# A change to a kernel

A Trainium2 kernel in raw Bass. Each change is traced through the code before it is run; then its result is given, and at the end why.

## The inputs

The reference program's inputs, by name, type and shape:

~~~text
x: float32 [16, 56, 128]
ctx_1024: float32 [16, 1500, 128]
mask_BxSxS2_ik1: int32 [16, 56, 1500]
g_xattn: float32 [2]
g_ffn: float32 [2]
L0_xattn_Wq: float32 [128, 128]
L0_xattn_bq: float32 [128]
L0_xattn_Wk: float32 [128, 128]
L0_xattn_bk: float32 [128]
L0_xattn_Wv: float32 [128, 128]
L0_xattn_bv: float32 [128]
L0_xattn_Wo: float32 [128, 128]
L0_xattn_bo: float32 [128]
L0_ffn_gate_w: float32 [128, 8]
L0_ffn_w1: float32 [8, 128, 512]
L0_ffn_b1: float32 [8, 512]
L0_ffn_w2: float32 [8, 512, 128]
L0_ffn_b2: float32 [8, 128]
L1_xattn_wq_kernel: float32 [128, 128]
L1_xattn_wq_bias: float32 [128]
L1_xattn_wk_kernel: float32 [128, 128]
L1_xattn_wk_bias: float32 [128]
L1_xattn_wv_kernel: float32 [128, 128]
L1_xattn_wv_bias: float32 [128]
L1_xattn_wo_kernel: float32 [128, 128]
L1_xattn_wo_bias: float32 [128]
L1_ffn_gate_W: float32 [128, 8]
L1_ffn_W1: float32 [8, 128, 64]
L1_ffn_b1: float32 [8, 64]
L1_ffn_W2: float32 [8, 64, 128]
L1_ffn_b2: float32 [8, 128]
L1_ffn_Ws1: float32 [128, 64]
L1_ffn_bs1: float32 [64]
L1_ffn_Ws2: float32 [64, 128]
L1_ffn_bs2: float32 [128]
L1_ffn_route_scale: float32 []
~~~

## The kernel

This version passes the check below. Parts that the changes do not touch are left out, as marked.

~~~python
from contextlib import ExitStack
import concourse.bass as bass
from concourse import mybir
ALU = mybir.AluOpType
ACT = mybir.ActivationFunctionType
AX = mybir.AxisListType
F32 = mybir.dt.float32
F16 = mybir.dt.float16
I32 = mybir.dt.int32
LAYERS = 2
B, S, D, S2 = 16, 56, 128, 1500
H = 16
HD = D // H
PAIRS = H // 2
PR = 2 * HD
G = B // 2
T = 2 * S
NB = LAYERS * B
KT, KP = 12, 125
CH, CW = 3, 500
KPC = CW // KP
KW = 128
VW = PR + 2
# ... lines 24 to 32 left out
NMAX = CH * PAIRS
MAXES_PER_KT = NMAX // KT
E_LAG = 3
AV_LAG = E_LAG + 2
# ... lines 37 to 41 left out
E1, F1 = 8, 64
NE = 8
COLS = {}
_at = 0
for _name, _n in (("wk0", D), ("wq0", D), ("wq1", D), ("wv0", D), ("wk1", D), ("wv1", D),
                  ("bk0", 1), ("bk1", 1), ("gate0", NE), ("gate1", NE), ("b1_0", E0 * F0C),
                  ("b1_1", E1 * F1 // 128), ("ws1", F1)):
# ... lines 49 to 52 left out
def has_k(s):
    return -1 <= s <= NB - 2
def has_v(s):
    return 0 <= s <= NB - 1
def has_m(s):
    return 0 <= s <= NB - 1
def has_q(s):
    return s % 2 == 1 and -1 <= s <= NB - 3
def has_a(s):
    return s % 2 == 1 and 3 <= s <= NB + 1
def has_f(s):
    return s % 2 == 0 and 4 <= s <= NB + 2
def has_end(s):
    return s % 2 == 1 and 5 <= s <= NB + 3
def has_mask(s):
    return s == 4 or s % 2 == 0 and B <= s <= NB - 4
def sums_last(s):
    return s == NB + 1
def ends(s):
    return s == NB + 3
def is_batch(n):
    return 0 <= n < NB
# ... lines 75 to 78 left out
def kv_uses(s):
    uses = []
    if has_k(s):
        uses += [(2, "k0", 1), (4, "k1", 1), (6, "k2", 1)]
    if has_v(s):
        first = 7 if has_f(s) else 8
        uses += [(first, "v0", 1), (first + 1, "v1", 1), (10, "v2", 1)]
    return uses
def f_uses(s):
    ct = [(1, "ct", 1)] * has_m(s - 1)
    uses, layer0 = [], layer_of(s - 3) == 0
# ... lines 90 to 112 stand in the diff
    return [(1, u[1]) for u in uses(s - 1) if u[0] == KT - 1 and not is_mid(s - 1, u[1])]
def experts_of(l, i):
    if l == 0:
        return 2 * i, 2 * i + 1
    e = 4 * (i // 2) + i % 2
    return e, e + 2
def raw_columns(e):
    return slice(F0C * 128 * (e % 7), F0C * 128 * (e % 7 + 1))
def gelu_parts(s):
    return 0 if not has_f(s) else 4 if layer_of(s - 3) == 0 else 2
def columns_of(e):
    return slice(D * (e % 4), D * (e % 4 + 1))
def before(uses, s, freed=False):
    return sum(u[2] if freed else 1 for t in range(-1, s) for u in uses(t))
def upto(uses, s, name, freed=False):
    n = before(uses, s, freed)
    for u in uses(s):
        n += u[2] if freed else 1
        if u[1] == name:
            return n
    raise KeyError((s, name))
def links(s):
# ... lines 135 to 143 left out
    if has_f(s):
        n += 6 + 3 * (layer_of(s - 3) == 1)
    if ends(s):
        n += 4
    return n
def pool_links(s):
# ... lines 150 to 156 left out
    if has_end(s) and not ends(s):
# ... lines 158 to 161 left out
def b_total(n, c):
    return sum(96 if layer_of(t) == 0 else 80 if opens_layer(t) and c == CH - 1 else 64 for t in range(n + 1))
def q_total(n):
    return sum(96 if layer_of(t) == 0 else 64 if opens_layer(t) else 48 for t in range(n + 1))
def qexp_total(n):
    return sum(32 if layer_of(t) == 0 else 16 for t in range(n % 2, n + 1, 2))
# ... lines 168 to 172 left out
STEPS = range(-1, NB + 4)
# ... lines 174 to 176 left out
def build(nc, x, ctxT, mask, wpack, bqrow, bcast, wo, bvc, w1_0, w2_0, b2_0, w1_1, w2_1, b2_1, ws2, bs1, out):
    with ExitStack() as ctx:
        def sb(name, shape, dt=F32):
            return ctx.enter_context(nc.sbuf_tensor(name, shape, dt))
        def ps(name, shape):
            return ctx.enter_context(nc.psum_tensor(name, shape, F32))
        def sem(name):
            return ctx.enter_context(nc.semaphore(name))
# ... lines 185 to 190 left out
        gains = sb("gains", [128, 4])
        tbo = sb("tbo", [T, LAYERS, D])
# ... lines 193 to 197 left out
        w1b = sb("w1b", [128, E1, F1])
        w2b = sb("w2b", [128, E1 // 2, D])
        ws2b = sb("ws2b", [F1, D])
        bs1b = sb("bs1b", [F1, 1])
        b2x = sb("b2x", [NE + 1, LAYERS, D])
# ... lines 203 to 232 left out
        stf, mvf = sb("stf", [T, 6]), sb("mvf", [T, 2])
        veq, rsq, rkq = sb("veq", [T, 1]), sb("rsq", [T, 1]), sb("rkq", [T, 1])
        vef, rsf = sb("vef", [T, 1]), sb("rsf", [T, 1])
        xnq = sb("xnq", [T, D])
        xnqT = sb("xnqT", [128, T])
        keepT = sb("keepT", [1, T])
        qhi = sb("qhi", [128, 2, 2, S], F16)
        qlo = sb("qlo", [128, 2, 2, S], F16)
        head_of = sb("head_of", [128, LAYERS, 2])
        mx = sb("mx", [T, 2, CH, PAIRS])
        m8 = sb("m8", [T, PAIRS])
        cc = sb("cc", [T, 2, 2, HP], F16)
        ct = sb("ct", [2 * PAIRS, T], F16)
# ... lines 246 to 252 stand in the diff
        lg = sb("lg", [T, NE])
        lmax, lneg = sb("lmax", [T, 1]), sb("lneg", [T, 1])
        ge = sb("ge", [T, NE])
        g1, g2 = sb("g1", [T, NE]), sb("g2", [T, NE])
        gp = sb("gp", [T, NE])
        top, rest = sb("top", [T, 8]), sb("rest", [T, NE])
        gsp = sb("gsp", [T, NE])
        gden, grd = sb("gden", [T, 1]), sb("grd", [T, 1])
        gate = sb("gate", [T, NE + 1])
        gateT = sb("gateT", [NE + 1, T])
        HR = sb("HR", [128, E0 * F0C, T])
        w1raw = HR[:, :, :].rearrange("p c t -> p (c t)")
        ysc = sb("ysc", [T, 2, 4, D])
        acc = sb("acc", [T, 2, D])
        pMX = ps("pMX", [128, 3, 512])
# ... lines 268 to 270 left out
        pF = ps("pF", [128, 512])
# ... lines 272 to 291 left out
        qexp_in = [sem("qexp_in0"), sem("qexp_in1")]
        shift_in = sem("shift_in")
        mask_done, masksum_done, keep_done = sem("mask_done"), sem("masksum_done"), sem("keep_done")
        maskop_done = sem("maskop_done")
        khi_done, klo_done = sem("khi_done"), sem("klo_done")
        kv_ready, kv_free = sem("kv_ready"), sem("kv_free")
        mx_ready, max_done = sem("mx_ready"), sem("max_done")
        cc_ready = sem("cc_ready")
# ... lines 300 to 305 stand in the diff
        logit_done, gexp_done, gate_done = sem("logit_done"), sem("gexp_done"), sem("gate_done")
        ysum_done = sem("ysum_done")
        gelu_done = sem("gelu_done")
        w1_hi, w1_split = sem("w1_hi"), sem("w1_split")
        x_done = sem("x_done")
        dve_link, pool_link = sem("dve_link"), sem("pool_link")
        stored = sem("stored")
        passed = sem("passed")
# ... lines 314 to 316 left out
        def groups(f):
            return lambda s: sum(f(t) for t in range(-1, s))
        q_count, a_count, f_count, end_count = groups(has_q), groups(has_a), groups(has_f), groups(has_end)
        gelu_count = groups(gelu_parts)
# ... lines 321 to 337 left out
        def _(sp):
# ... lines 339 to 391 left out
            def step(st):
                s = st.s
                if has_m(s - 1):
                    sp.wait_ge(f_free, st.at(lambda s: upto(f_uses, s, "ct", True)))
                    apart(sp)
                    for h in range(2):
# ... lines 398 to 402 left out
                        sp.dma_start(to.rearrange("r p j q -> r (p j q)"), ct[PAIRS * h:PAIRS * (h + 1), :]
# ... lines 404 to 421 left out
                if s <= NB - 3:
# ... lines 423 to 428 left out
                if has_k(s):
                    key_chunk(st, 1, 0)
                    if has_q(s) and s >= 0:
                        sp.wait_ge(f_free, st.at(lambda s: upto(f_uses, s, "q", True)))
                        apart(sp)
                    if s >= 1:
                        sp.wait_ge(mx_ready, st.at(lambda s: NMAX * s))
# ... lines 436 to 455 left out
        def _(pool):
# ... lines 457 to 476 left out
            def links_before(s):
                return sum(pool_links(t) for t in range(-1, s))
            def low_part(st, c):
# ... lines 480 to 482 left out
                pool.wait_ge(kv_free, st.at(lambda s: upto(kv_uses, s, f"k{c}", True)))
# ... lines 484 to 503 left out
            def step(st):
                s = st.s
                linked = [0]
                def link(ins):
                    linked[0] += 1
                    ins.then_inc(pool_link, 1)
                    pool.wait_ge(pool_link, links_before(s) + linked[0])
                if has_q(s):
                    pool.wait_ge(statq_done, q_count(s) + 1)
                    apart(pool)
                    link(nc.gpsimd.tensor_scalar(veq[:, :], mvq[:, 1:2], EPS, None, ALU.add))
                    link(nc.gpsimd.tensor_tensor(rsq[:, :], veq[:, :], mhalf[:, :], ALU.pow))
# ... lines 516 to 518 left out
                    link(nc.gpsimd.tensor_tensor(rkq[:, :], rsq[:, :], keep[:, :], ALU.mult))
                    if s >= 1:
                        pool.wait_ge(f_ready, upto(f_uses, s - 2, "qT"))
                        apart(pool)
                    nc.gpsimd.tensor_scalar(xnq[:, :], xg((s + 1) // 2), mvq[:, 0:1], rkq[:, :],
                                            ALU.subtract, ALU.mult).then_inc(xnq_done, 1)
# ... lines 525 to 530 left out
                if is_batch(s - 2):
                    l = layer_of(s - 2)
                    pool.wait_ge(f_free, upto(f_uses, s, "sum", True))
                    apart(pool)
                    if s >= 4:
                        pool.wait_ge(f_ready, upto(f_uses, s - 2 + (s + 1) % 2, "y"))
                        apart(pool)
                    link(nc.gpsimd.tensor_tensor(OM[:, s % 2, :], OM[:, s % 2, :], rden[:, :], ALU.mult))
                    nc.gpsimd.tensor_tensor(ON[:, :, s % 2, :], OM[:, s % 2, :].rearrange("p (r q) -> p r q", r=2),
                                            bvE[:, l, :].unsqueeze(2).broadcast_to([128, 2, S]),
                                            ALU.add).then_inc(on_done, 1)
                mask_part(st, 2)
                low_part(st, 2)
                expert_low(st, 2)
                expert_low(st, 3)
                if has_a(s):
                    pool.wait_ge(statf_done, a_count(s) + 1)
                    apart(pool)
                    link(nc.gpsimd.tensor_scalar(vef[:, :], mvf[:, 1:2], EPS, None, ALU.add))
                    link(nc.gpsimd.tensor_tensor(rsf[:, :], vef[:, :], mhalf[:, :], ALU.pow))
# ... lines 551 to 564 stand in the diff
                    nc.gpsimd.tensor_tensor(acc[:, 1, :], ysc[:, 0, 0, :], ysc[:, 0, 1, :], ALU.add).then_inc(ysum_done, 1)
                    pool.wait_ge(ysum_done, end_count(s) + 1)
# ... lines 567 to 573 stand in the diff
                    pool.wait_ge(mask_in, 16 * (maskraw_count(s) + 1))
                    apart(pool)
                    nc.gpsimd.tensor_scalar(maskraw[:, :], maskin[:, :], 0, -BIG, ALU.is_equal, ALU.mult
                                            ).then_inc(mask_done, 1)
                assert linked[0] == pool_links(s), (s, linked[0], pool_links(s))
                if s <= NB - 3:
                    for c in range(CH):
                        cols = slice(c * CW, (c + 1) * CW)
                        if c == 0:
                            pool.wait_ge(c_in, st.at(lambda s: 16 * (s + 2)))
                            apart(pool)
                        if s >= 0:
                            pool.wait_ge(kv_ready, st.at(lambda s: upto(kv_uses, s, f"v{c}")))
# ... lines 587 to 593 left out
        def _(act):
# ... lines 595 to 610 left out
            def early_loads(s, kt):
                if s == -1 and kt == 5:
                    act.wait_ge(f_free, upto(f_uses, s, "q", True))
# ... lines 614 to 629 left out
                if s == 0 and kt == 8:
                    act.dma_start(b2x[0:NE, 0, :], b2_0).then_inc(f_in, 16)
                    act.dma_start(b2x[:, 1, :], b2_1).then_inc(f_in, 16)
                    act.dma_start(ws2b[:, :], ws2).then_inc(f_in, 16)
                    act.dma_start(bs1b[:, :], bs1).then_inc(f_in, 16)
                if s == 0 and kt == 11:
                    act.wait_ge(bc_in, 16)
                    nc.scalar.activation(gains[:, :], bc[:, GX:GX + 4], ACT.Tanh).then_inc(init_a, 1)
            def exps(st, kt, h):
                back, tile = tile_at(kt, E_LAG)
                if not is_batch(st.s - back):
                    return
                slot = tile % RING
                act.wait_ge(st_ready, st.at(lambda s: 2 * (KT * (s - back) + tile) + h + 1))
                if h == 0 and (st.s > back or tile >= RING):
                    act.wait_ge(av_done, st.at(lambda s: KT * (s - back) + tile - RING + 1))
                nc.scalar.activation(P[0:KP, slot, h * 4 * T:(h + 1) * 4 * T], pST[0:KP, h, 0:4 * T], ACT.Exp,
                                     scale=EXP_SCALE).then_inc(exp_done, 1)
            def gelus(s):
                act.wait_ge(f_free, upto(f_uses, s, "h7", True) if layer_of(s - 3) == 0 else upto(f_uses, s - 1, "h1", True))
                if layer_of(s - 3) == 0:
                    for part in range(4):
                        two = HR[:, 2 * F0C * part:2 * F0C * (part + 1), :]
                        nc.scalar.activation(two, two, ACT.Gelu).then_inc(gelu_done, 1)
                else:
                    nc.scalar.activation(HR[:, 0:4, :], HR[:, 0:4, :], ACT.Gelu).then_inc(gelu_done, 1)
                    nc.scalar.activation(HR[0:F1, 4, :], HR[0:F1, 4, :], ACT.Gelu).then_inc(gelu_done, 1)
            def step(st):
                s = st.s
                def evacuate(kt):
                    for use in [u[1] for u in kv_uses(s) if u[0] == kt]:
                        c = int(use[1])
                        act.wait_ge(kv_ready, st.at(lambda s: upto(kv_uses, s, use)))
# ... lines 663 to 675 left out
                for kt in range(KT):
                    side_by_side = has_m(s) and layer_of(s) == 0
                    if has_f(s) and kt == 10:
# ... lines 679 to 681 left out
                    if not side_by_side and not (has_f(s) and kt == 10):
                        evacuate(kt)
                    exps(st, kt, 1)
                    if side_by_side and not (has_f(s) and kt == 10):
# ... lines 686 to 694 left out
                    if kt == 11 and has_a(s):
                        act.wait_ge(logit_done, st.at(lambda s: a_count(s) + 1))
                        if layer_of(s - 2) == 0:
                            nc.scalar.activation(ge[:, :], lg[:, :], ACT.Exp, bias=lneg[:, :], scale=1.0
                                                 ).then_inc(gexp_done, 1)
                        else:
                            nc.scalar.activation(ge[:, :], lg[:, :], ACT.Exp, scale=-1.0).then_inc(gexp_done, 1)
                    if kt == 9 and has_f(s) and not sums_last(s + 1):
                        gelus(s)
                    if kt == 3 and sums_last(s):
# ... lines 705 to 707 left out
        def _(dve):
# ... lines 709 to 713 left out
            nc.vector.memset(b2x[:, 0, :], 0.0).then_inc(init_w, 1)
# ... lines 715 to 721 left out
            def scaled(name, width):
                a = COLS[name][0]
                return nc.vector.tensor_scalar(W[:, a:a + width], W[:, a:a + width], QK_SCALE, None, ALU.mult)
# ... lines 725 to 741 left out
            def key_bias():
                dve.wait_ge(bias_in, 16 * 5)
                nc.vector.tensor_scalar(bkp[:, :], bkp[:, :], QK_SCALE, None, ALU.mult).then_inc(init_b, 1)
# ... lines 745 to 752 left out
            def masks():
# ... lines 754 to 756 left out
                for k, (a, b) in enumerate(((0, HD), (HD, PR), (PR, PR + 1), (PR + 1, VW))):
                    nc.vector.tensor_reduce(rowmask[:, k:k + 1], ig[:, :, a:b], AX.XY, ALU.add).then_inc(init_l, 1)
                dve.wait_ge(init_l, 5)
                nc.vector.tensor_tensor(headmask[:, :], rowmask[:, 0:2], rowmask[:, 2:4], ALU.add).then_inc(init_l, 1)
            def output_biases():
# ... lines 762 to 764 left out
                for l in range(LAYERS):
                    nc.vector.tensor_scalar(tbo[:, l, :], bc[0:T, BO + l * D:BO + (l + 1) * D], gains[0:T, l:l + 1], None,
                                            ALU.mult).then_inc(init_l, 1)
                dve.wait_ge(init_l, 8)
            def links_before(s):
                return sum(links(t) for t in range(-1, s))
            def step(st):
                s = st.s
                linked = [0]
                def link(ins, alone=False):
                    linked[0] += 1
                    k = linked[0]
                    ins.then_inc(dve_link, 1)
                    dve.wait_ge(dve_link, st.at(lambda s: links_before(s) + k))
                    if alone:
                        apart(dve)
                def ready(sem_, uses, back, name):
                    dve.wait_ge(sem_, st.at(lambda s: upto(uses, s - back, name)))
                def freed(sem_, uses, back, name):
                    dve.wait_ge(sem_, st.at(lambda s: upto(uses, s - back, name, True)))
                def hidden(back, use):
                    e, t = int(use[1]), s - back
                    ready(f_ready, f_uses, back, use)
                    if layer_of(t - 2 if has_a(t) else t - 3) == 0:
                        nc.vector.tensor_tensor(
                            HR[:, F0C * e:F0C * (e + 1), :], pF[:, 0:F0C * T].rearrange("p (c t) -> p c t", c=F0C),
                            w("b1_0")[:, F0C * e:F0C * (e + 1)].unsqueeze(2).broadcast_to([128, F0C, T]),
                            ALU.add).then_inc(f_free, 1)
                    elif e == 0:
                        nc.vector.tensor_tensor(
                            HR[:, 0:4, :], pF[:, 0:4 * T].rearrange("p (c t) -> p c t", c=4),
                            w("b1_1").unsqueeze(2).broadcast_to([128, 4, T]), ALU.add).then_inc(f_free, 1)
                    else:
                        nc.vector.tensor_scalar(HR[0:F1, 4, :], pF[0:F1, 0:T], bs1b[:, 0:1], None, ALU.add
                                                ).then_inc(f_free, 1)
                def from_fh(back, use):
                    if use == "qT":
                        ready(f_ready, f_uses, back, use)
                        nc.vector.tensor_copy(xnqT[:, :], pF[:, 0:T]).then_inc(f_free, 1)
                        nc.vector.tensor_copy(keepT[:, :], pF[0:1, 128:128 + T]).then_inc(f_free, 1)
                    elif use == "q":
                        ready(f_ready, f_uses, back, use)
# ... lines 807 to 810 left out
                        q = pF[:, 0:T].rearrange("p (b q) -> p b q", b=2)
                        own = head_of[:, layer_of(s + 1), :]
                        for j in range(2):
                            link(nc.vector.tensor_scalar(qhi[:, :, j, :], q, own[:, j:j + 1], None, ALU.mult))
                        for j in range(2):
                            nc.vector.scalar_tensor_tensor(out=qlo[:, :, j, :], in0=q, scalar=own[:, j:j + 1],
                                                           in1=qhi[:, :, j, :], op0=ALU.mult, op1=ALU.subtract
                                                           ).then_inc(f_free, 1)
# ... lines 819 to 825 stand in the diff
                            dve.wait_ge(shift_in, 32 * (s - 1))
                        nc.vector.tensor_copy(ct[:, :], pF[0:2 * PAIRS, 0:T // 2].bitcast(F16)).then_inc(f_free, 1)
                    elif use == "sum":
                        if s > 2:
                            dve.wait_ge(on_done, st.at(lambda s: s - 2))
                        nc.vector.reciprocal(rden[:, :], pF[:, 0:T]).then_inc(f_free, 1)
                    elif use == "y":
                        if s >= 5:
                            dve.wait_ge(xnf_done, a_count(s))
                            dve.wait_ge(f_ready, upto(f_uses, s - 2, "xT"))
                        nc.vector.scalar_tensor_tensor(out=xnf[:, :], in0=pF[0:T, 0:D], scalar=gains[0:T, l:l + 1],
# ... lines 837 to 844 stand in the diff
                            link(nc.vector.tensor_copy(xnfT[:, :], pF[:, 0:T]))
                            link(nc.vector.tensor_copy(xfhi[:, :], pF[:, 0:T]))
                            nc.vector.tensor_tensor(xflo[:, :], pF[:, 0:T], xfhi[:, :], ALU.subtract).then_inc(f_free, 1)
                        else:
                            nc.vector.tensor_copy(xnfT[:, :], pF[:, 0:T]).then_inc(f_free, 1)
                    elif use == "lg":
                        nc.vector.tensor_copy(lg[:, :], pF[0:T, 0:NE]).then_inc(f_free, 1)
                        freed(f_free, f_uses, back, use)
                        if l == 0:
                            link(nc.vector.tensor_reduce(lmax[:, :], lg[:, :], AX.X, ALU.max))
                        nc.vector.tensor_scalar(lneg[:, :], lmax[:, :] if l == 0 else lg[:, 0:1], -1.0, None,
                                                ALU.mult).then_inc(logit_done, 1)
                    elif use == "gT":
                        nc.vector.tensor_copy(gateT[:, :], pF[0:NE + 1, 0:T]).then_inc(f_free, 1)
                    elif use == "yb":
# ... lines 860 to 874 stand in the diff
                    else:
                        from_fy(back, use)
                def shares(kt):
                    p = ge if layer_of(s - 3) == 0 else gp
                    if kt == 1:
                        dve.wait_ge(gexp_done, a_count(s))
                        if layer_of(s - 3) == 1:
                            link(nc.vector.tensor_scalar(g1[:, :], ge[:, :], 1.0, None, ALU.add))
                            link(nc.vector.reciprocal(g2[:, :], g1[:, :]))
                            link(nc.vector.tensor_scalar(gp[:, :], g2[:, :], bc[0:T, RS:RS + 1], None, ALU.mult))
                    if kt == 2:
                        link(nc.vector.max(out=top[:, :], in_=p[:, :]))
                    if kt == 3:
                        link(nc.vector.memset(top[:, 2:8], -1.0e30))
                        link(nc.vector.match_replace(out=rest[:, :], in_to_replace=top[:, :], in_values=p[:, :], imm_value=0.0))
                    if kt == 4:
                        link(nc.vector.tensor_tensor(gden[:, :], top[:, 0:1], top[:, 1:2], ALU.add))
                        link(nc.vector.tensor_tensor(gsp[:, :], p[:, :], rest[:, :], ALU.subtract))
                    if kt == 5:
                        link(nc.vector.reciprocal(grd[:, :], gden[:, :]))
                        nc.vector.tensor_scalar(gate[:, 0:NE], gsp[:, :], grd[:, :], None, ALU.mult).then_inc(gate_done, 1)
                def largest(m):
                    c, i = divmod(m, PAIRS)
                    p = HP * (1 - m % 2) + i // 2 if layer_of(s) == 0 else i
                    nc.vector.tensor_reduce(mx[:, s % 2, c, p:p + 1], pMX[0:T, m % 3, 0:CW], AX.X, ALU.max
                                            ).then_inc(max_done, 1)
                if s == 3:
                    dve.wait_ge(f_in, 16 * 4)
                for kt in range(KT):
# ... lines 904 to 907 left out
                    if kt == 0 and has_m(s - 1):
                        dve.wait_ge(max_done, st.at(lambda s: NMAX * s))
                        link(nc.vector.tensor_reduce(m8[:, :], mx[:, (s - 1) % 2, :, :].rearrange("t c p -> t p c"), AX.X, ALU.max))
                        if s > 1:
                            dve.wait_ge(f_ready, st.at(lambda s: upto(f_uses, s - 1, "ct")))
                        mh = m8[:, :].rearrange("t (h p) -> t h p", h=2)
                        link(nc.vector.tensor_scalar(cc[:, :, 0, :], mh, 1.0 / BIG, None, ALU.mult))
                        nc.vector.scalar_tensor_tensor(out=cc[:, :, 1, :], in0=cc[:, :, 0, :], scalar=-BIG, in1=mh,
                                                       op0=ALU.mult, op1=ALU.add).then_inc(cc_ready, 1)
                    if kt == AV_LAG and is_batch(s - 2):
                        dve.wait_ge(av_done, st.at(lambda s: KT * (s - 1)))
                        if s >= 4:
                            dve.wait_ge(on_done, st.at(lambda s: s - 3))
                        of = pO[:, 0:2 * T].rearrange("p (r j q) -> p j r q", r=2, j=2)
                        om = OM[:, s % 2, :].rearrange("p (r q) -> p r q", r=2)
                        link(nc.vector.tensor_scalar(om, of[:, 0], headmask[:, 0:1], None, ALU.mult))
                        nc.vector.scalar_tensor_tensor(out=om, in0=of[:, 1], scalar=headmask[:, 1:2], in1=om,
# ... lines 925 to 930 stand in the diff
                        largest(m)
                    for use in [u[1] for u in f_uses(s) if u[0] == kt and is_mid(s, u[1])]:
                        from_f(0, use)
                    if has_m(s):
                        m = MAXES_PER_KT * kt + 1
                        dve.wait_ge(mx_ready, st.at(lambda s: NMAX * s + m + 1))
                        largest(m)
                    if has_f(s):
# ... lines 939 to 951 stand in the diff
                                                       op0=ALU.mult, op1=ALU.add).then_inc(x_done, 1)
                    if has_q(s) and kt == 1:
                        if s + 1 >= B:
                            dve.wait_ge(x_done, st.at(lambda s: (s + 1 - B) // 2 + 1))
                        if s >= 1:
                            dve.wait_ge(xnq_done, q_count(s))
                        if s == -1:
                            dve.wait_ge(x0_in, 16)
                        if s == 1:
                            dve.wait_ge(x_in, 16)
                        link(nc.vector.bn_stats(stq[:, :], xg((s + 1) // 2)), alone=True)
# ... lines 963 to 979 left out
        def _(pe):
# ... lines 981 to 989 left out
            def score_half(st, kt, h):
                back, tile = tile_at(kt, E_LAG)
                n = st.s - back
# ... lines 993 to 999 left out
                for i in range(HP):
# ... lines 1001 to 1004 left out
                    mm = nc.tensor.matmul(pST[0:keys.stop - keys.start, h, i * T:(i + 1) * T],
# ... lines 1006 to 1008 left out
                mm.then_inc(st_ready, 1)
            def weigh(st, kt):
                back, last = tile_at(kt, AV_LAG)
                if not is_batch(st.s - back) or last % 2 == 0:
                    return
                b = (st.s - back) % 2
                if last == 1:
                    pe.wait_ge(kv_free, st.at(lambda s: upto(kv_uses, s - back, "v2", True)))
                    if st.s > back:
                        pe.wait_ge(o_free, st.at(lambda s: s - back))
                for tile in (last - 1, last):
                    for r in range(2):
                        pe.wait_ge(exp_done, 2 * (KT * (st.s - back) + tile) + r + 1)
                        for g in range(4):
                            p = 4 * r + g
                            mm = nc.tensor.matmul(pO[32 * g:32 * g + VW, r * T:(r + 1) * T],
# ... lines 1025 to 1027 left out
                    mm.then_inc(av_done, 1)
            def max_scores(st, m):
# ... lines 1030 to 1035 left out
                if n > 0 or m > 2:
                    pe.wait_ge(max_done, NMAX * n + m - 2)
# ... lines 1038 to 1042 left out
                nc.tensor.matmul(pMX[0:T, m % 3, 0:CW], qmax[rows, b, slot, :, :].rearrange("r j q -> r (j q)"),
                                 kop[rows, b, slot, c * CW:(c + 1) * CW], start=True, stop=True).then_inc(mx_ready, 1)
            def step(st):
# ... lines 1046 to 1054 left out
                def free(sem_, uses, name):
                    first = before(uses, s) == 0 and uses(s)[0][1] == name
                    if not first:
                        def n(s):
                            u = [x for x in uses(s) if x[1] == name][0]
                            return upto(uses, s, name, True) - u[2]
                        pe.wait_ge(sem_, st.at(n))
                def project(kt):
                    for use in [u[1] for u in kv_uses(s) if u[0] == kt]:
                        c = int(use[1])
                        free(kv_free, kv_uses, use)
                        if use[0] == "k":
# ... lines 1067 to 1072 left out
                            for i, (m, x_) in enumerate(((Whi, Chi), (Whi, Clo), (Wlo, Chi))):
                                mm = nc.tensor.matmul(pKV[:, 0:CW], m[:, l, 0, :], x_[:, b, cols],
                                                      start=(i == 0), stop=(i == 2))
                        else:
                            l = layer_of(s)
                            for i in range(KPC):
                                first = (KPC * c + i) * KP
                                rows = min(KW, S2 - first)
                                cols = slice(first, first + rows)
                                for k, (x_, m) in enumerate(((Chi, Whi), (Chi, Wlo), (Clo, Whi))):
                                    mm = nc.tensor.matmul(pKV[0:rows, i * D:(i + 1) * D], x_[:, s % 2, cols], m[:, l, 1, :],
                                                          start=(k == 0), stop=(k == 2))
                        mm.then_inc(kv_ready, 1)
# ... lines 1086 to 1092 stand in the diff
                    elif use == "y":
                        pe.wait_ge(on_done, st.at(lambda s: s - 1))
                        l = layer_of(s - 2)
                        for r in range(2):
                            mm = nc.tensor.matmul(pF[0:T, 0:D], ON[:, r, :, :].rearrange("p b q -> p (b q)"), woE[:, l, r, :],
                                                  start=(r == 0), stop=(r == 1))
                    elif use == "xT":
                        pe.wait_ge(xnf_done, st.at(lambda s: a_count(s) + 1))
                        mm = nc.tensor.transpose(pF[:, 0:T], xnf[:, :], ident[0:T, 0:T])
                    elif use == "lg":
                        mm = nc.tensor.matmul(pF[0:T, 0:NE], xnfT[:, :], w(f"gate{layer_of(s - 2)}"),
                                              start=True, stop=True)
                    elif use == "gT":
                        pe.wait_ge(gate_done, st.at(lambda s: f_count(s) + 1))
                        mm = nc.tensor.transpose(pF[0:NE + 1, 0:T], gate[:, :], ident[0:T, 0:T])
                    elif use == "ct":
                        pe.wait_ge(cc_ready, st.at(lambda s: s))
                        mm = nc.tensor.transpose(pF[0:2 * PAIRS, 0:T // 2].bitcast(F16),
# ... lines 1111 to 1119 stand in the diff
                        if use == "y0" or use == "y1" and layer_of(s - 3) == 0:
                            pe.wait_ge(gelu_done, gelu_count(s) + (0 if sums_last(s) else 1 + int(use[1])))
                        if use == "y2":
                            pe.wait_ge(gelu_done, gelu_count(s))
# ... lines 1124 to 1132 stand in the diff
                                                          start=(c == 0), stop=(c == F0C - 1))
                            else:
# ... lines 1135 to 1141 stand in the diff
                        pe.wait_ge(xnq_done, st.at(lambda s: q_count(s) + 1))
                        nc.tensor.transpose(pF[:, 0:T], xnq[:, :], ident[0:T, 0:T])
                        nc.tensor.transpose(pF[0:1, 128:128 + T], keep[:, :], ident[0:T, 0:T]).then_inc(f_ready, 1)
                    elif use == "q":
                        l = layer_of(s + 1)
                        wq, bq = w(f"wq{l}"), bq_row[:, l * D:(l + 1) * D]
                        if l == 0:
                            wq = w("wk0")
                        if s == -1:
                            pe.wait_ge(init_q, 1)
                            pe.wait_ge(bias_in, 16 * 5)
                        nc.tensor.matmul(pF[:, 0:T], wq, xnqT[:, :], start=True, stop=False)
                        nc.tensor.matmul(pF[:, 0:T], bq, keepT[:, :],
                                         start=False, stop=True).then_inc(f_ready, 1)
                    else:
# ... lines 1157 to 1160 left out
                        if l == 0:
                            for c in range(F0C):
                                for i, (w1, x_) in enumerate(((w1hi, xfhi), (w1hi, xflo), (w1lo, xfhi))):
                                    mm = nc.tensor.matmul(pF[:, c * T:(c + 1) * T], w1[:, e, c * 128:(c + 1) * 128],
                                                          x_[:, :], start=(i == 0), stop=(i == 2))
                        elif e == 0:
                            for c in range(4):
                                mm = nc.tensor.matmul(
                                    pF[:, c * T:(c + 1) * T],
                                    w1b[:, 2 * c:2 * c + 2, :].rearrange("d e f -> d (e f)"),
                                    xnfT[:, :], start=True, stop=True)
                        else:
                            mm = nc.tensor.matmul(pF[0:F1, 0:T], w("ws1"), xnfT[:, :], start=True, stop=True)
                        mm.then_inc(f_ready, 1)
                def issue(use):
                    if use in ("qT", "q") or use[0] == "h":
                        product(use)
                    else:
                        small(use)
                def mids(kt):
                    for use in [u[1] for u in f_uses(s) if u[0] == kt and is_mid(s, u[1])]:
                        issue(use)
                for kt in range(KT):
# ... lines 1184 to 1187 left out
                    experts = [u[1] for u in f_uses(s) if u[0] == kt and early(u[1])]
                    if experts:
# ... lines 1190 to 1195 left out
                        small("y0")
                        small("y1")
# ... lines 1198 to 1207 left out
                    else:
                        if apart_ and not late:
                            max_scores(st, m0)
                        weigh(st, kt)
                        score_half(st, kt, 0)
                        if apart_ and late:
                            max_scores(st, m0)
                        mids(kt)
                        project(kt)
                        if apart_:
# ... lines 1218 to 1223 stand in the diff
    import numpy as np
    import concourse.bacc as bacc
    from concourse.bass_utils import run_bass_kernel_spmd
    def arr(name):
        return np.asarray(inputs[name])
    def pairs_last(a):
        return a.reshape(a.shape[:-1] + (PAIRS, PR)).swapaxes(-1, -2).reshape(a.shape)
    x0 = arr("x")
    wq = [arr("L0_xattn_Wq").T, arr("L1_xattn_wq_kernel")]
# ... lines 1233 to 1265 left out
~~~

## The check

Each version is built for the chip and then run in the instruction-level simulator with its race detector on. The run must end, and the outputs must be finite and agree with the reference within bounds. A version can fail by a data race, a semaphore race, a deadlock, NaN or inf, wrong values, a read of memory that it has not written, or a refusal by the build. The simulator fills memory that was never written with NaN and refuses most reads of bytes that still belong to an earlier tile.

## Change 1, to the kernel above

~~~diff
--- before.py
+++ after.py
@@ -90,23 +90,32 @@
     if has_q(s):
         uses += [(2, "qT", 2), (3, "q", 2)] if s < 0 else [(4, "qT", 2), (6, "q", 2)]
     if has_end(s) and not sums_last(s):
-        uses += [(1, "y2", 0), (2, "y3", 1), (3, "yb", 1)]
+        uses += [(1, "y2", 0), (2, "y3", 1), (3, "yb", 1)] * (not ends(s))
     if is_batch(s - 2):
         uses.append((6 - s % 2, "sum", 1))
-    if sums_last(s):
-        uses += [(5, "y0", 0), (5, "y1", 1), (6, "yb", 1)]
     if has_a(s):
-        uses += [(7, "y", 1)] + [(7, "y2", 0), (7, "y3", 1)] * sums_last(s)
-        uses += [(9, "xT", 1), (10, "h0", 1), (10, "lg", 1), (11, "h1", 1)]
+        uses += [(6 if sums_last(s) else 7, "y", 1), (9, "xT", 1)]
+        uses += [(10, "lg", 1), (10, "h0", 1)] if sums_last(s) else [(10, "h0", 1), (10, "lg", 1)]
+        uses += [(11, "h1", 1)]
     if has_f(s):
         if layer0:
             uses += [(k, f"h{e}", 1) for e, k in zip(range(2, 8), (0, 1, 2, 3, 7, 8))]
         uses.append((6, "gT", 1))
-    if has_f(s) and not sums_last(s + 1):
+    if has_f(s) and s < NB:
         uses += [(10, "y0", 0), (10, "y1", 1)]
     return sorted(ct + uses, key=lambda u: u[0])
+def last_uses(s):
+    if sums_last(s):
+        return [(5, "y0", 0), (5, "y1", 1), (7, "y2", 0), (7, "y3", 1), (7, "yb", 1)]
+    if s == NB + 2:
+        return [(10, "y0", 0), (10, "y1", 1)]
+    if ends(s):
+        return [(1, "yb", 1), (2, "y2", 0), (2, "y3", 1)]
+    return []
+def is_last(s, use):
+    return use in ("y0", "y1", "y2", "y3", "yb") and s > NB
 def is_mid(s, use):
-    return use in ("ct", "h0") or use == "sum" and s % 2 == 0
+    return use == "ct" or use == "h0" and not sums_last(s) or use == "sum" and s % 2 == 0
 def issued_before(uses, s, kt):
     if kt > 0:
         return [(0, u[1]) for u in uses(s) if u[0] == kt - 1 and not is_mid(s, u[1])]
@@ -246,7 +255,7 @@
         OM = sb("OM", [128, 2, T])
         rden = sb("rden", [128, T])
         ON = sb("ON", [128, 2, 2, S])
-        XF = sb("XF", [T, D])
+        XF = sb("XF", [T, 2, D])
         xnf = sb("xnf", [T, D])
         xnfT = sb("xnfT", [128, T])
         xfhi, xflo = sb("xfhi", [128, T], F16), sb("xflo", [128, T], F16)
@@ -300,6 +309,7 @@
         st_ready, exp_done = sem("st_ready"), sem("exp_done")
         av_done, o_free = sem("av_done"), sem("o_free")
         f_ready, f_free = sem("f_ready"), sem("f_free")
+        last_ready, last_free = sem("last_ready"), sem("last_free")
         statq_done, xnq_done = sem("statq_done"), sem("xnq_done")
         statf_done, xnf_done = sem("statf_done"), sem("xnf_done")
         on_done = sem("on_done")
@@ -551,14 +561,20 @@
                     if s >= 5:
                         pool.wait_ge(f_ready, upto(f_uses, s - 2, "xT"))
                         apart(pool)
-                    nc.gpsimd.tensor_scalar(xnf[:, :], XF[:, :], mvf[:, 0:1], rsf[:, :],
+                    nc.gpsimd.tensor_scalar(xnf[:, :], XF[:, s // 2 % 2, :], mvf[:, 0:1], rsf[:, :],
                                             ALU.subtract, ALU.mult).then_inc(xnf_done, 1)
                 if has_end(s) and not ends(s):
-                    pool.wait_ge(f_free, upto(f_uses, s if sums_last(s) else s - 1, "y1", True))
+                    if sums_last(s):
+                        pool.wait_ge(last_free, upto(last_uses, s, "y1", True))
+                    else:
+                        pool.wait_ge(f_free, upto(f_uses, s - 1, "y1", True))
                     apart(pool)
                     y0, y1 = ysc[:, 0, 0:2, :], ysc[:, 1, 0:2, :]
                     link(nc.gpsimd.tensor_tensor(y0, y0, ysc[:, 0, 2:4, :], ALU.add))
-                    pool.wait_ge(f_free, upto(f_uses, s, "y3", True))
+                    if sums_last(s):
+                        pool.wait_ge(last_free, upto(last_uses, s, "y3", True))
+                    else:
+                        pool.wait_ge(f_free, upto(f_uses, s, "y3", True))
                     apart(pool)
                     link(nc.gpsimd.tensor_tensor(y1, y1, ysc[:, 1, 2:4, :], ALU.add))
                     link(nc.gpsimd.tensor_tensor(y0, y0, y1, ALU.add))
@@ -567,7 +583,10 @@
                     apart(pool)
                     g = 2 + layer_of(s - 4)
                     link(nc.gpsimd.tensor_scalar(acc[:, 1, :], acc[:, 1, :], gains[0:T, g:g + 1], None, ALU.mult))
-                    pool.wait_ge(f_free, upto(f_uses, s, "yb", True))
+                    if sums_last(s):
+                        pool.wait_ge(last_free, upto(last_uses, s, "yb", True))
+                    else:
+                        pool.wait_ge(f_free, upto(f_uses, s, "yb", True))
                     apart(pool)
                     nc.gpsimd.tensor_tensor(xg((s - 5) // 2), acc[:, 1, :], acc[:, 0, :], ALU.add).then_inc(x_done, 1)
                 if has_mask(s):
@@ -819,7 +838,12 @@
                     else:
                         hidden(back, use)
                 def from_fy(back, use):
-                    ready(f_ready, f_uses, back, use)
+                    src, freeing = pF, f_free
+                    if is_last(s - back, use):
+                        ready(last_ready, last_uses, back, use)
+                        src, freeing = pMX[:, 2 if use == "yb" else int(use[1]) // 2, :], last_free
+                    else:
+                        ready(f_ready, f_uses, back, use)
                     l = layer_of(s - back - 2)
                     if use == "ct":
                         if s > 1:
@@ -837,8 +861,9 @@
                                                        in1=xg((s - back - 3) // 2), op0=ALU.mult, op1=ALU.add
                                                        ).then_inc(f_free, 1)
                         freed(f_free, f_uses, back, use)
-                        link(nc.vector.tensor_tensor(XF[:, :], xnf[:, :], tbo[:, l, :], ALU.add))
-                        link(nc.vector.bn_stats(stf[:, :], XF[:, :]), alone=True)
+                        xf = XF[:, (s - back) // 2 % 2, :]
+                        link(nc.vector.tensor_tensor(xf, xnf[:, :], tbo[:, l, :], ALU.add))
+                        link(nc.vector.bn_stats(stf[:, :], xf), alone=True)
                         nc.vector.bn_aggr(mvf[:, :], stf[:, :]).then_inc(statf_done, 1)
                     elif use == "xT":
                         if l == 0:
@@ -860,15 +885,15 @@
                         l = layer_of(s - 4)
                         if s >= 7:
                             dve.wait_ge(x_done, end_count(s))
-                        nc.vector.scalar_tensor_tensor(out=acc[:, 0, :], in0=pF[0:T, 0:D], scalar=gains[0:T, 2 + l:3 + l],
-                                                       in1=XF[:, :], op0=ALU.mult, op1=ALU.add).then_inc(f_free, 1)
+                        nc.vector.scalar_tensor_tensor(out=acc[:, 0, :], in0=src[0:T, 0:D], scalar=gains[0:T, 2 + l:3 + l],
+                                                       in1=XF[:, (s - back - 2) // 2 % 2, :], op0=ALU.mult, op1=ALU.add).then_inc(freeing, 1)
                     elif use in ("y1", "y3"):
                         k = int(use[1]) // 2
                         if k == 0 and end_count(s - back):
                             dve.wait_ge(ysum_done, end_count(s - back))
-                        nc.vector.tensor_tensor(ysc[:, k, :, :], pF[0:T, 0:4 * D].rearrange("t (e d) -> t e d", e=4),
+                        nc.vector.tensor_tensor(ysc[:, k, :, :], src[0:T, 0:4 * D].rearrange("t (e d) -> t e d", e=4),
                                                 gate[:, 4 * k:4 * k + 4].unsqueeze(2).broadcast_to([T, 4, D]),
-                                                ALU.mult).then_inc(f_free, 1)
+                                                ALU.mult).then_inc(freeing, 1)
                 def from_f(back, use):
                     if use in ("qT", "q") or use[0] == "h":
                         from_fh(back, use)
@@ -925,6 +950,8 @@
                                                        op0=ALU.mult, op1=ALU.add).then_inc(o_free, 1)
                     for back, use in issued_before(f_uses, s, kt):
                         from_f(back, use)
+                    for back, use in issued_before(last_uses, s, kt):
+                        from_f(back, use)
                     if has_m(s):
                         m = MAXES_PER_KT * kt
                         dve.wait_ge(mx_ready, st.at(lambda s: NMAX * s + m + 1))
@@ -939,13 +966,14 @@
                         shares(kt)
                     if ends(s) and kt == 3:
                         dve.wait_ge(x_done, end_count(s))
+                        dve.wait_ge(last_free, upto(last_uses, s, "y3", True))
                         y0, y1 = ysc[:, 0, 0:2, :], ysc[:, 1, 0:2, :]
                         link(nc.vector.tensor_tensor(y0, y0, ysc[:, 0, 2:4, :], ALU.add))
                         link(nc.vector.tensor_tensor(y1, y1, ysc[:, 1, 2:4, :], ALU.add))
                         link(nc.vector.tensor_tensor(y0, y0, y1, ALU.add))
                         link(nc.vector.tensor_tensor(acc[:, 1, :], ysc[:, 0, 0, :], ysc[:, 0, 1, :], ALU.add))
                     if ends(s) and kt == 11:
-                        dve.wait_ge(f_free, upto(f_uses, s, "yb", True))
+                        dve.wait_ge(last_free, upto(last_uses, s, "yb", True))
                         g = 2 + layer_of(s - 4)
                         nc.vector.scalar_tensor_tensor(out=xg((s - 5) // 2), in0=acc[:, 1, :],
                                                        scalar=gains[0:T, g:g + 1], in1=acc[:, 0, :],
@@ -1086,7 +1114,15 @@
                 def early(use):
                     return use in ("y0", "y1") and not sums_last(s)
                 def small(use):
-                    free(f_free, f_uses, use)
+                    into, signal = pF, f_ready
+                    if is_last(s, use):
+                        into, signal = pMX[:, 2 if use == "yb" else int(use[1]) // 2, :], last_ready
+                        if sums_last(s) and use == "y0":
+                            pe.wait_ge(max_done, NMAX * NB)
+                        if s == NB + 2 and use == "y0":
+                            pe.wait_ge(last_free, before(last_uses, s, True))
+                    else:
+                        free(f_free, f_uses, use)
                     if use == "sum":
                         pe.wait_ge(o_free, st.at(lambda s: s - 1))
                         mm = nc.tensor.matmul(pF[:, 0:T], sel[:, :], OM[:, s % 2, :], start=True, stop=True)
@@ -1111,9 +1147,12 @@
                                                  cc[:, :, :, :].rearrange("t h i p -> t (h i p)"), ident16[0:T, 0:T])
                     elif use == "yb":
                         l = layer_of(s - 4)
+                        if is_last(s, use):
+                            pe.wait_ge(gelu_done, gelu_count(s))
+                            pe.wait_ge(f_free, upto(f_uses, s - 1, "gT", True))
                         if l == 1:
-                            nc.tensor.matmul(pF[0:T, 0:D], HR[0:F1, 4, :], ws2b[:, :], start=True, stop=False)
-                        mm = nc.tensor.matmul(pF[0:T, 0:D], gateT[:, :], b2x[:, l, :], start=(l == 0), stop=True)
+                            nc.tensor.matmul(into[0:T, 0:D], HR[0:F1, 4, :], ws2b[:, :], start=True, stop=False)
+                        mm = nc.tensor.matmul(into[0:T, 0:D], gateT[:, :], b2x[:, l, :], start=(l == 0), stop=True)
                     else:
                         if s == 4 or s == 5:
                             pe.wait_ge(w2_in[int(use[1])], 32)
@@ -1124,9 +1163,9 @@
                         l = layer_of(s - 4 if s % 2 else s - 3)
                         i = int(use[1])
                         if l == 1 and i % 2:
-                            pe.wait_ge(f_ready, upto(f_uses, s, f"y{i - 1}"))
+                            pe.wait_ge(signal, upto(last_uses if is_last(s, use) else f_uses, s, f"y{i - 1}"))
                         for e in experts_of(l, i):
-                            o = pF[0:T, columns_of(e)]
+                            o = into[0:T, columns_of(e)]
                             if l == 0:
                                 for c in range(F0C):
                                     mm = nc.tensor.matmul(o, HR[:, F0C * e + c, :], w2a[:, e, c, :],
@@ -1135,7 +1174,7 @@
                                 half = slice(F1 * (e % 2), F1 * (e % 2 + 1))
                                 mm = nc.tensor.matmul(o, HR[half, e // 2, :], w2b[half, e // 2, :],
                                                       start=True, stop=True)
-                    mm.then_inc(f_ready, 1)
+                    mm.then_inc(signal, 1)
                 def product(use):
                     free(f_free, f_uses, use)
                     if use == "qT":
@@ -1218,6 +1257,8 @@
                             max_scores(st, m0 + 1)
                         score_half(st, kt, 1)
                     for use in [u[1] for u in f_uses(s) if u[0] == kt and not is_mid(s, u[1]) and not early(u[1])]:
+                        issue(use)
+                    for use in [u[1] for u in last_uses(s) if u[0] == kt]:
                         issue(use)
             run_steps(step)
 def kernel(**inputs):
~~~

### Trace

1. The hunks in order:
   - `f_uses` drops y0..yb at steps 33 to 35, moves y to kt 6 at step 33, and puts lg before h0 there. `last_uses` and `is_last` are new, and `is_mid` excludes h0 at 33.
   - `XF` becomes `[T, 2, D]`, and the semaphores `last_ready` and `last_free` are added.
   - Pool indexes XF by step and waits on `last_free` at 33.
   - DVE `from_fy` picks `src` and `freeing`; y writes one XF slot and yb reads the other. yb, y1 and y3 follow `src`.
   - The DVE loop walks `last_uses`. The end block gets one wait added and one changed.
   - PE `small` picks `into` and `signal`, with pMX bank 0 for y0/y1, bank 1 for y2/y3 and bank 2 for yb. yb gains gelu and gT waits. The PE loop issues `last_uses`.

2. Use lists by hand, NB = 32.
   - `f_uses(32)`: ct, sum, gT, with no y0 before or after the change.
   - `f_uses(33)`: sum 5, y 6, xT 9, lg 10, h0 10, h1 11.
   - `f_uses(34)`: gT 6. `f_uses(35)`: empty, since the list is multiplied by False.
   - Steps up to 31 keep their lists, because `s < NB` admits the same even steps 4 to 30. Step 34 has moved to `last_uses`.

3. Counts of the new semaphores.
   - `last_ready` at 33: y0 1, y1 2, y2 3, y3 4, yb 5. At 34: y0 6, y1 7. At 35: yb 8, y2 9, y3 10.
   - `last_free`: y1 1, y3 2, yb 3; then y1 4; then yb 5, y3 6.
   - PE makes one increment per small use through `mm.then_inc(signal, 1)`. DVE increments only in y1, y3 and yb, and y0 and y2 carry 0. The counts agree, and each semaphore has one incrementing engine, so no wait can be met by a foreign increment.

4. Does PE overwrite max scores still being read in pMX? The y0 at 33 waits `max_done >= NMAX * NB` = 768, the total of 32 steps of 24 reductions. No `max_scores` follows step 31. All three banks are free, and later uses at 33 follow in the PE queue.

5. Bank reuse later.
   - At 34, y0 waits `before(last_uses, 34, True)` = 3, so DVE has finished y1, y3 and yb of 33.
   - At 35, yb goes to bank 2 and y2 to bank 1, last read at counts 3 and 2. Both reads are done.
   - The y1 read of 34 is in bank 0, which PE does not touch again.
   - No same-bank pair of PE write and DVE read is left open.

6. Row tiles: y0 uses rows 0:64 and y1 rows 64:128 in one bank, and the Trainium skill's PSUM page makes that a collision if they run together. `pe.wait_ge(signal, upto(last_uses ...))` gives `last_ready >= 1` at 33 and 6 at 34. For y3 it gives 3, and 9 at 35. Each is the completion count of the preceding use. yb lies in its own bank. Its two matmuls form one group, `start=True` then `start=False`, so no other group's `first_mm` clears their bits.

7. Operands of PE's small uses.
   - y0 at 33 waits `gelu_count(33)`, which covers both gelus of step 32. Those the ACT branch `kt == 3 and sums_last(s)` should run, though its body is left out.
   - At 34, y0 waits one more than `gelu_count(34)`, the first activation on `HR[:, 0:4]`.
   - At 35, yb is now ahead of y2. Is `HR[0:F1, 4]` finished by then? yb waits `gelu_count(35)`, which includes both activations of 34.
   - `gateT`: yb waits `upto(f_uses, s - 1, "gT", True)`. The name exists in steps 32 and 34, so there is no KeyError.

8. HR overwrite. At 33, h0 is copied by DVE at kt 11 and h1 at kt 0 of 34. PE reads HR for y0..y3 and yb at kt 5 and 7. DVE has already waited `last_ready >= 5` at kt 8, so those reads are complete. The gateT copy of 34 has the same cover.

9. h0 is no longer mid at 33. PE issues lg, h0 at the end of kt 10. DVE takes `issued_before(..., 11)`, which yields lg, h0 in the same order. `free` for h0 is lg's release, given by lg's copy. ACT waits `logit_done` at kt 11, which does not depend on h0. The orders agree on all sides.

10. XF slots.
   - At 3, y writes 3 // 2 % 2 = 1; at 5, yb reads (5 - 2) // 2 % 2 = 1, and y then writes 0.
   - At 31, slot 1 is written. At 33, y at kt 7 writes 16 % 2 = 0 before yb at kt 8 reads 15 % 2 = 1. At 35, yb reads 16 % 2 = 0.
   - Pool reads `s // 2 % 2`, the slot just written, behind `statf_done`. Reuse of a slot is behind `xnf_done >= a_count(s)`.
   - Could a rolled loop freeze this period-four index? `run_steps` is left out, but the same bodies use raw waits such as `dve.wait_ge(xnf_done, a_count(s))`, which need a distinct trip per step.

11. Deadlock at 33.
   - PE at kt 5 issues sum, which needs `o_free` 32 from DVE kt 5, then y0 and y1. y0 needs ACT kt 3 and old maxima.
   - PE at kt 6 issues y, which needs `on_done` 32. Pool gives it after DVE's sum at kt 6, and DVE's y0 and y1 wait only for PE kt 5.
   - DVE's y at kt 7 releases `statf_done`. Pool then does xnf, then waits `last_free` 1, 2, 3.
   - DVE's y3 and yb at kt 8 need only PE kt 7 and Pool's step-31 `ysum_done` and `x_done`. No cycle appears.

12. ysc and acc at the end.
   - At 34, y1 waits `ysum_done >= 15`, reached by Pool in 33 after all its ysc reads except those of slice 0, with its final sum done too. That covers y3 at 35.
   - At 35, yb waits `x_done >= 15` before writing `acc[:, 0]`.
   - The kt 3 block waits `last_free >= 6`, covering ysc from y1 and y3, and also yb. At kt 11, `last_free >= 5` is met already; `acc[:, 1]` is behind its link.

13. Links: y still has two links in step 33, the end block four, and Pool's end block the same set. No link was added or moved across a step, so the asserts hold on the printed lines.

14. Legality and space: DVE reads one PSUM input per operation; PE output is 512 fp32, one bank. `pMX[:, k, :]` leaves a 2-D pattern that slices like pF. XF grows by 512 bytes per partition; the total cannot be formed from the printed lines.

15. Nothing found fails. The riskiest access is PE's write of y0 into bank 0 at 34, after y1 there was read at 33; it is closed by `pe.wait_ge(last_free, before(last_uses, s, True))` = 3. The remaining doubt lies in omitted lines that might name removed uses. The forecast is that the version should pass.

Verdict before the run: it passes the check (chance of passing: 86 in 100).

### Result

The version passed the check. It also gave the right result on a Trainium2 chip.

## Why change 1 passed

A near version failed with a data race:

~~~text
RaceCondition: Single-core race (core 0)
READ(ysc) without proper synchronization with prior op WRITE(ysc) which is DVE instruction #1577, but this READ is only synchronized with DVE instructions through #1576.
Prior Instruction I-9883 : DVE TensorTensor wait:S[ysum_done]>=15 out=[dt.float32@ysc_set:[[1024, 112], [1, 512]]] in=[dt.float32@pMX_set:[[1536, 112], [1, 512]], dt.float32@gate_set:[[9, 112], [1, 4], [0, 128]]] op=AluOpType.mult  update:S[last_free]++1
[cut]
~~~

From that version to this one:

~~~diff
--- before.py
+++ after.py
@@ -967,4 +967,5 @@
                     if ends(s) and kt == 3:
                         dve.wait_ge(x_done, end_count(s))
+                        dve.wait_ge(last_free, upto(last_uses, s, "y3", True))
                         y0, y1 = ysc[:, 0, 0:2, :], ysc[:, 1, 0:2, :]
                         link(nc.vector.tensor_tensor(y0, y0, ysc[:, 0, 2:4, :], ALU.add))
~~~

The easiest place to break is DVE's final block at step 35, whose first add reads `ysc[:, 0]`, written by y1 of step 34. Before the change, y2 of step 35 needed PE to wait `f_free` for y1's release, and DVE's `f_ready` wait then carried that back. With separate pMX banks, PE makes no such wait at step 35. The added `dve.wait_ge(last_free, upto(last_uses, s, "y3", True))` waits for 6, and y1 is count 4.

The near version differs only by that line. Its message names the writer: I-9883 waits `ysum_done>=15`, updates `last_free`, and writes ysc from the start of its first half. Only y1 carries that wait, and `end_count(34)` is 15. The reader is not named in the printed text; likely it is the first add. DVE was synchronized only through #1576, one short of #1577.

The rule comes from the message: a DVE read needs proper synchronization with the earlier DVE write, here a semaphore wait that covers it. The Trainium skill's VectorE page agrees that same-engine read-after-write is not made safe by the DRAIN. The near version was not run on a chip in what is shown.

The trace in hindsight. Step 12 decided it: `last_free >= 6` covers "ysc from y1 and y3". Two steps contain false words. Step 11 says DVE's y3 needs "Pool's step-31 ysum_done"; that wait stands under `k == 0`, so y1 has it (14 at step 33) and y3 does not. For the same reason its words "DVE's y0 and y1 wait only for PE kt 5" are false for y1, which also waits for Pool's `ysum_done`; that count comes from step 31, so no cycle follows. Step 12 says "except those of slice 0"; `ysum_done` sits on the sum that reads `ysc[:, 0, 0, :]` and `ysc[:, 0, 1, :]`, so no read is excepted. Step 15 ranked PE's bank 0 write as riskiest, not this read. Step 7 rested on an omitted ACT body, step 10 on the omitted `run_steps`. The passing result settles those doubts and the one about removed names in omitted lines.

To carry over. When uses of one shared PSUM bank are moved to separate banks, list the DVE reads of SBUF results that the old bank-release waits had also ordered, and check that each now has a wait covering its writer.
